# A change to a kernel

A Trainium2 kernel in Tile for eight cores. Each change is traced through the code before it is run; then its result is given, and at the end why.

## The inputs

From the reference program:

~~~python
kernel_name = 'mk_flamingo_gated_d1_seqx_r4_33381a'
~~~

The reference program's inputs, by name, type and shape, before any split over the cores:

~~~text
x: bfloat16 [8, 512, 256]
ctx_1024: bfloat16 [8, 512, 256]
g_xattn: bfloat16 [1]
g_ffn: bfloat16 [1]
L0_xattn_Wq: bfloat16 [256, 256]
L0_xattn_bq: bfloat16 [256]
L0_xattn_Wk: bfloat16 [256, 256]
L0_xattn_bk: bfloat16 [256]
L0_xattn_Wv: bfloat16 [256, 256]
L0_xattn_bv: bfloat16 [256]
L0_xattn_Wo: bfloat16 [256, 256]
L0_xattn_bo: bfloat16 [256]
L0_ffn_gate_w: bfloat16 [8, 256]
L0_ffn_gate_b: bfloat16 [8]
L0_ffn_expert_w: bfloat16 [8, 256, 256]
L0_ffn_expert_b: bfloat16 [8, 256]
~~~

## The kernel

This version passes the check below.

~~~python
import heapq
from contextlib import ExitStack
import concourse.bass as bass
import concourse.tile as tile
from concourse import mybir
from concourse.libnrt import ArmIdentity, get_dma_mask_from_physical
BF = mybir.dt.bfloat16
F32 = mybir.dt.float32
I32 = mybir.dt.int32
U32 = mybir.dt.uint32
ACTF = mybir.ActivationFunctionType
ALU = mybir.AluOpType
AX = mybir.AxisListType
ARMS = 256
GROUPS = [list(range(8))]
def input_shard_spec():
    b = ("core_a", "core_b", "hbm")
    return {"x": (b, None, None), "ctx_1024": (b, None, None)}
def kernel(tc, ins, outs):
    with ExitStack() as es:
        Kernel(tc, ins, outs, es).build()
HOP = {"P": 200, "A": 230, "V": 140, "G": 100, "D": 0}
class Op:
    def __init__(self, name, eng, ns, deps, fn, takes=0, frees=(), at=0):
        self.name, self.eng, self.ns, self.deps, self.fn = name, eng, ns, deps, fn
        self.takes, self.frees, self.at = takes, frees, at
        self.rank = 0
def list_schedule(ops, banks):
    by = {o.name: o for o in ops}
    for o in reversed(ops):
        if o.name.startswith("mo1.") and "mo0.%d" % (int(o.name[4:]) + 1) in by:
            nxt = by["mo0.%d" % (int(o.name[4:]) + 1)]
            o.rank = max(o.rank, nxt.rank + nxt.ns + 1500)
        for d in o.deps:
            p = by[d]
            p.rank = max(p.rank, o.rank + o.ns + HOP[p.eng])
    end, free_at, todo, order, now = {}, {}, list(ops), [], 0
    held = 0
    releases = []
    while todo:
        while releases and releases[0][0] <= now:
            held -= heapq.heappop(releases)[1]
        started = False
        for eng in {o.eng for o in todo}:
            if free_at.get(eng, 0) > now:
                continue
            ready = [o for o in todo if o.eng == eng and o.at <= now and held + o.takes <= banks
                     and all(d in end and end[d] + HOP[by[d].eng] - (60 if by[d].eng == eng else 0) * (eng != "P")
                             - (HOP["P"] if by[d].eng == eng == "P" else 0) <= now for d in o.deps)]
            if not ready:
                continue
            o = max(ready, key=lambda o: o.rank)
            todo.remove(o)
            order.append((now, o))
            end[o.name] = now + o.ns
            free_at[eng] = now + o.ns
            held += o.takes
            for f in o.frees:
                heapq.heappush(releases, (now + o.ns, f))
            started = True
        if not started:
            now += 10
    return order
class Kernel:
    def __init__(self, tc, ins, outs, es):
        self.tc, self.nc, self.ins, self.out = tc, tc.nc, ins, outs[0]
        self.cst = es.enter_context(tc.tile_pool(name="cst", bufs=1))
        self.wrk = es.enter_context(tc.tile_pool(name="wrk", bufs=4))
        self.psum = es.enter_context(tc.tile_pool(name="psum", bufs=BANKS, space=bass.MemoryType.PSUM))
        self.junk = es.enter_context(tc.tile_pool(name="junk", bufs=1, space=bass.MemoryType.PSUM))
        self.ops = []
        self.tmp = {}
    def const(self, name, shape, dtype=BF):
        tile_ = self.cst.tile(shape, dtype, name=name)
        setattr(self, name, tile_)
        return tile_
    def bank(self, key, shape, dtype=F32):
        self.tmp[key] = self.psum.tile(shape, dtype, name="ps")
        return self.tmp[key]
    def work(self, key, shape, dtype=BF):
        self.tmp[key] = self.wrk.tile(shape, dtype, name=key.split(".")[0])
        return self.tmp[key]
    def op(self, name, eng, ns, deps, fn, **kw):
        self.ops.append(Op(name, eng, ns, deps, fn, **kw))
    def build(self):
        tc, nc = self.tc, self.nc
        E = mybir.EngineType
        with tc.manual_schedule(engines={E.PE, E.Activation, E.DVE, E.Pool, E.SP}):
            self.loads()
            self.prepare_ops()
            for t in range(4):
                self.tile_ops(t)
            for at in (*FORCED, *range(*FILL)):
                self.op("fill.%d" % at, "P", 250, (), self.filler, at=at)
                self.ops[-1].rank = 10**6 * (at in FORCED)
            order = list_schedule(self.ops, BANKS)
            cc, es = None, ExitStack()
            with es:
                for now, o in order:
                    if o.eng == "D":
                        if cc is None:
                            cc = es.enter_context(
                                tc.collective(replica_groups=GROUPS, shared_outs=[self.recv[:]], sems=4))
                        o.fn(cc)
                    else:
                        o.fn()
    def filler(self):
        self.nc.tensor.matmul(out=self.pw[:], lhsT=self.warm[:, 0:128], rhs=self.warm[:], start=True, stop=True)
    def send(self, cc, t):
        nc, out = self.nc, self.out
        send_tile(self.tc, cc, t, self.recv, self.y)
        nc.sync.dma_start(out=out[0, 128 * t:128 * t + 128, :], in_=self.y[:, t])
        nc.sync.dma_start(out=out[1:8, 128 * t:128 * t + 128, :].rearrange("r p d -> p r d"),
                          in_=self.recv[:, t, 1:8])
    def loads(self):
        nc, ins, const = self.nc, self.ins, self.const
        V, S, P, T = nc.vector, nc.scalar, nc.gpsimd, nc.tensor
        x_sb = const("x_sb", [128, 4, 256])
        for h, eng in enumerate((nc.sync, S)):
            eng.dma_start(out=x_sb[:, 2 * h:2 * h + 2],
                          in_=ins["x"][0, 256 * h:256 * h + 256].rearrange("(t p) d -> p t d", p=128))
        cT = const("cT", [128, 2, 512])
        nc.sync.dma_start_transpose(out=cT[:], in_=ins["ctx_1024"][0])
        self.wt = {}
        for n in ("k", "q", "v", "o"):
            self.wt[n] = const("wt_" + n, [128, 2, 256])
            nc.sync.dma_start_transpose(out=self.wt[n][:], in_=ins["L0_xattn_W" + n][:, :])
        ewT = const("ewT", [128, 2, 8, 256])
        for e in range(0, 8, 2):
            nc.sync.dma_start_transpose(
                out=ewT[:, :, e:e + 2, :].rearrange("p c e o -> p c (e o)"),
                in_=ins["L0_ffn_expert_w"][e:e + 2].rearrange("e o h -> (e o) h"))
        ident = const("ident", [128, 128])
        V.memset(ident[:], 0.0)
        P.affine_select(out=ident[:], in_=ident[:], pattern=[[-1, 128]], compare_op=ALU.not_equal,
                        fill=1.0, base=0, channel_multiplier=1)
        warm = const("warm", [128, 512])
        V.memset(warm[:], 0.0)
        ones = const("ones", [1, 128])
        V.memset(ones[:], 1.0)
        gcol, bqc, bvc = const("gcol", [128, 2]), const("bqc", [128, 2]), const("bvc", [128, 2])
        rows, gw_sb, eb_sb = const("rows", [1, 264]), const("gw_sb", [8, 256]), const("eb_sb", [8, 256])
        pmi, pmb, pm = const("pmi", [128, 1], I32), const("pmb", [128, 1], I32), const("pm", [128, 2], F32)
        P.iota(pmi[:], pattern=[[0, 1]], base=0, channel_multiplier=1)
        iot = const("iot", [128, 2, 8], U32)
        P.iota(iot[:], pattern=[[0, 2], [1, 8]], base=0, channel_multiplier=0)
        with nc.allow_non_contiguous_dma("bias vectors as columns"):
            P.dma_start(out=bqc[:], in_=ins["L0_xattn_bq"][:].rearrange("(c p) -> p c", p=128))
            S.dma_start(out=bvc[:], in_=ins["L0_xattn_bv"][:].rearrange("(c p) -> p c", p=128))
            P.dma_start(out=gcol[:, 0:1], in_=ins["g_xattn"][:].partition_broadcast(128))
            P.dma_start(out=gcol[:, 1:2], in_=ins["g_ffn"][:].partition_broadcast(128))
        P.dma_start(out=rows[:, 0:256], in_=ins["L0_xattn_bo"][None, :])
        mask = const("mask", [128, 64])
        V.memset(mask[:], 1.0)
        nhalf = const("nhalf", [128, 2], F32)
        V.memset(nhalf[:], -0.5)
        V.tensor_scalar(out=pmb[:], in0=pmi[:], scalar1=4, scalar2=1, op0=ALU.logical_shift_right, op1=ALU.bitwise_and)
        V.tensor_scalar(out=pm[:, 1:2], in0=pmb[:], scalar1=0.25, scalar2=None, op0=ALU.mult)
        V.tensor_scalar(out=pm[:, 0:1], in0=pmb[:], scalar1=-0.25, scalar2=0.25, op0=ALU.mult, op1=ALU.add)
        kT = const("kT", [128, 2, 576])
        V.memset(kT[:, :, 0:64], 0.0)
        vxo, vxe = const("vxo", [128, 4, 16, 17]), const("vxe", [128, 4, 16, 17])
        V.memset(vxo[:, :, :, 16:17], 1.0)
        V.memset(vxe[0:64, 0, :, :], 0.0)
        const("recv", [128, 4, 8, 256])
        const("xT", [128, 2, 512])
        const("qx", [128, 2, 2, 512])
        const("y", [128, 4, 256])
        const("tg", [128, 2], F32)
        const("bqm", [128, 2, 2], F32)
        const("mv1", [128, 4, 2], F32)
        const("rs1", [128, 4], F32)
        const("brow", [1, 256])
        const("wto", [128, 2, 256])
        const("gwt", [128, 2, 8])
        S.activation(out=self.tg[:, 0:1], in_=nhalf[:, 0:1], func=ACTF.Exp)
        self.pw = self.junk.tile([128, 512], F32, name="pw")
        for _ in range(8):
            self.filler()
    def prepare_ops(self):
        nc, op, tmp = self.nc, self.op, self.tmp
        V, S, P, T = nc.vector, nc.scalar, nc.gpsimd, nc.tensor
        x_sb, mv, rs = self.x_sb, self.mv1, self.rs1
        for h in range(2):
            for t in (2 * h, 2 * h + 1):
                def bn(t=t):
                    st = self.work("st1.%d" % t, [128, 6], F32)
                    V.bn_stats(out=st[:], in_=x_sb[:, t])
                def ag(t=t):
                    V.bn_aggr(out=mv[:, t], in_=tmp["st1.%d" % t][:])
                op("bn1.%d" % t, "V", 335, (), bn, at=2700 + 350 * h)
                op("ag1.%d" % t, "V", 75, ("bn1.%d" % t,), ag)
            def ad(h=h):
                V.tensor_scalar(out=rs[:, 2 * h:2 * h + 2], in0=mv[:, 2 * h:2 * h + 2, 1], scalar1=1e-5, scalar2=None,
                                op0=ALU.add)
            def pw(h=h):
                P.tensor_tensor(out=rs[:, 2 * h:2 * h + 2], in0=rs[:, 2 * h:2 * h + 2], in1=self.nhalf[:], op=ALU.pow)
            op("ad1.%d" % h, "V", 70, ("ag1.%d" % (2 * h), "ag1.%d" % (2 * h + 1)), ad)
            op("pw1.%d" % h, "G", 664, ("ad1.%d" % h,), pw)
            for t in (2 * h, 2 * h + 1):
                def xn(t=t):
                    o = self.work("xn.%d" % t, [128, 256])
                    V.tensor_scalar(out=o[:], in0=x_sb[:, t], scalar1=mv[:, t, 0:1], scalar2=rs[:, t:t + 1],
                                    op0=ALU.subtract, op1=ALU.mult)
                def tr(t=t):
                    self.transposes("pxt.%d" % t, tmp["xn.%d" % t])
                def cp(t=t):
                    S.copy(out=self.xT[:, :, 128 * t:128 * t + 128], in_=tmp["pxt.%d" % t][:])
                op("xn1.%d" % t, "V", 256, ("pw1.%d" % h,), xn)
                op("tr1.%d" % t, "P", 120, ("xn1.%d" % t,), tr, takes=1)
                op("cp1.%d" % t, "A", 264, ("tr1.%d" % t,), cp, frees=(1,))
        for co in range(2):
            def km(co=co):
                pk = self.bank("pk.%d" % co, [128, 512])
                for ci in range(2):
                    T.matmul(out=pk[:], lhsT=self.wt["k"][:, ci, 128 * co:128 * co + 128], rhs=self.cT[:, ci, :],
                             start=(ci == 0), stop=(ci == 1))
            def kc(co=co):
                S.copy(out=self.kT[:, co, 64:576], in_=tmp["pk.%d" % co][:])
            op("km.%d" % co, "P", 640, (), km, takes=1, at=4700)
            op("kc.%d" % co, "A", 478, ("km.%d" % co,), kc, frees=(1,))
        def bqm():
            for r in range(2):
                V.tensor_scalar(out=self.bqm[:, r, :], in0=self.bqc[:], scalar1=self.pm[:, r:r + 1], scalar2=None,
                                op0=ALU.mult)
        op("bqm", "V", 260, (), bqm, at=4300)
        for h in range(2):
            hs = slice(256 * h, 256 * h + 256)
            for co in range(2):
                def qm(h=h, hs=hs, co=co):
                    pq = self.bank("pq.%d%d" % (h, co), [128, 256])
                    for ci in range(2):
                        T.matmul(out=pq[:], lhsT=self.wt["q"][:, ci, 128 * co:128 * co + 128], rhs=self.xT[:, ci, hs],
                                 start=(ci == 0), stop=(ci == 1))
                def qa(h=h, hs=hs, co=co):
                    pq = tmp["pq.%d%d" % (h, co)]
                    for r in range(2):
                        out, sc, bi = self.qx[:, co, r, hs], self.pm[:, r:r + 1], self.bqm[:, r, co:co + 1]
                        if co == 0:
                            S.activation(out=out, in_=pq[:], func=ACTF.Identity, scale=sc, bias=bi)
                        else:
                            V.tensor_scalar(out=out, in0=pq[:], scalar1=sc, scalar2=bi, op0=ALU.mult, op1=ALU.add)
                op("qm.%d%d" % (h, co), "P", 250, ("cp1.%d" % (2 * h), "cp1.%d" % (2 * h + 1)), qm, takes=1, at=5900)
                op("qa.%d%d" % (h, co), "A" if co == 0 else "V", 900, ("qm.%d%d" % (h, co), "bqm"), qa, frees=(1,))
        for m in range(4):
            def vm(m=m):
                pv = self.bank("pv.%d" % m, [128, 256])
                for ci in range(2):
                    T.matmul(out=pv[:], lhsT=self.cT[:, ci, 128 * m:128 * m + 128], rhs=self.wt["v"][:, ci, :],
                             start=(ci == 0), stop=(ci == 1))
            def vc(m=m):
                V.tensor_copy(out=self.vxo[:, m, :, 0:16], in_=tmp["pv.%d" % m][:].rearrange("p (h d) -> p h d", h=16))
            op("vm.%d" % m, "P", 250, (), vm, takes=1, at=6900)
            op("vc.%d" % m, "V", 335, ("vm.%d" % m,), vc, frees=(1,))
        for h in range(2):
            def shift(h=h):
                a, b = 2 * h, 2 * h + 2
                P.dma_start(out=self.vxe[64:128, a:b], in_=self.vxo[0:64, a:b])
                lo, hi = (0, 1) if h == 0 else (1, 3)
                P.dma_start(out=self.vxe[0:64, lo + 1:hi + 1], in_=self.vxo[64:128, lo:hi])
            op("vs.%d" % h, "G", 1000, ("vc.%d" % (2 * h), "vc.%d" % (2 * h + 1)), shift)
        def masks():
            mask = self.mask
            P.affine_select(out=mask[0:64, :], in_=mask[0:64, :], pattern=[[-1, 64]], compare_op=ALU.is_ge,
                            fill=0.0, base=0, channel_multiplier=1)
            P.affine_select(out=mask[64:128, :], in_=mask[64:128, :], pattern=[[1, 64]], compare_op=ALU.is_ge,
                            fill=0.0, base=0, channel_multiplier=-1)
        def late_dma():
            P.dma_start(out=self.gw_sb[:], in_=self.ins["L0_ffn_gate_w"][:, :])
            P.dma_start(out=self.rows[:, 256:264], in_=self.ins["L0_ffn_gate_b"][None, :])
            P.dma_start(out=self.eb_sb[:], in_=self.ins["L0_ffn_expert_b"][:, :])
        op("masks", "G", 370, ("pw1.1",), masks)
        op("late", "G", 1500, ("vs.1",), late_dma)
        for t in range(4):
            for r in range(0, 8, 2):
                def clear(t=t, r=r):
                    P.memset(self.recv[:, t, r:r + 2].rearrange("p r d -> p (r d)").bitcast(F32), 0.0)
                op("clear.%d%d" % (t, r), "G", 241, ("late",), clear)
        def brow_m():
            pc = self.bank("pc", [1, 256])
            for r in range(2):
                T.matmul(out=pc[:], lhsT=self.bvc[:, r:r + 1], rhs=self.wt["o"][:, r, :], start=(r == 0), stop=False)
            T.matmul(out=pc[:], lhsT=self.ones[:, 0:1], rhs=self.rows[:, 0:256], start=False, stop=True)
        def brow_c():
            V.tensor_scalar(out=self.brow[:], in0=tmp["pc"][:], scalar1=self.tg[0:1, 0:1], scalar2=None, op0=ALU.mult)
            V.tensor_scalar(out=self.wto[:], in0=self.wt["o"][:], scalar1=self.tg[:, 0:1], scalar2=None, op0=ALU.mult)
        def gw_m():
            pg = self.bank("pg", [128, 2, 8], BF)
            for c in range(2):
                T.transpose(out=pg[:, c, :], in_=self.gw_sb[:, 128 * c:128 * c + 128], identity=self.ident[0:8, 0:8])
        def gw_c():
            V.tensor_copy(out=self.gwt[:], in_=tmp["pg"][:])
        def tanh():
            S.activation(out=self.tg[:], in_=self.gcol[:], func=ACTF.Tanh)
        op("tanh", "A", 95, (), tanh, at=4800)
        op("brm", "P", 400, (), brow_m, takes=1, at=8200)
        op("brc", "V", 680, ("brm", "tanh"), brow_c, frees=(1,))
        op("gwm", "P", 100, ("late",), gw_m, takes=1, at=13500)
        op("gwc", "V", 80, ("gwm",), gw_c, frees=(1,))
    def transposes(self, key, src):
        p = self.bank(key, [128, 2, 128], BF)
        for c in range(2):
            self.nc.tensor.transpose(out=p[:, c, :], in_=src[:, 128 * c:128 * c + 128], identity=self.ident[:])
    def tile_ops(self, t):
        nc, tmp = self.nc, self.tmp
        V, S, P, T = nc.vector, nc.scalar, nc.gpsimd, nc.tensor
        k = lambda s: "%s.%d" % (s, t)
        h = t // 2
        def op(name, eng, ns, deps, fn, **kw):
            self.op(k(name), eng, ns, tuple(d[1:] if d[0] == "@" else d if "." in d else k(d) for d in deps), fn, **kw)
        for j in range(4):
            def sm(j=j):
                ps = self.bank(k("s%d" % j), [128, 2, 2, 2, 64])
                for hg in range(2):
                    for b in range(2):
                        w = 2 * t + b
                        T.matmul(out=ps[:, hg, b], lhsT=self.kT[32 * j:32 * j + 32, hg, 64 * w:64 * w + 128],
                                 rhs=self.qx[32 * j:32 * j + 32, hg, :, 64 * w:64 * w + 64], start=True, stop=True)
            def ex(j=j):
                pT = self.work(k("pT%d" % j), [128, 2, 2, 2, 64])
                S.activation(out=pT[:], in_=tmp[k("s%d" % j)][:], func=ACTF.Exp)
            def mk(j=j):
                pv = tmp[k("pT%d" % j)][:].rearrange("p g b r q -> p (g b r) q")
                eng = P if (t, j) in POOL_MASKS else V
                eng.tensor_tensor(out=pv, in0=pv, in1=self.mask[:].unsqueeze(1).broadcast_to([128, 8, 64]),
                                  op=ALU.mult)
            op("sm%d" % j, "P", 290, ("qa.%d0" % h, "qa.%d1" % h, "kc.0", "kc.1"), sm, takes=1)
            op("ex%d" % j, "A", 478, ("sm%d" % j,), ex, frees=(1,))
            if (t, j) in POOL_MASKS:
                op("mk%d" % j, "G", 1107, ("ex%d" % j, "@masks"), mk)
            else:
                op("mk%d" % j, "V", 335, ("ex%d" % j, "@masks"), mk)
        def av():
            po = self.bank(k("po"), [128, 2, 10, 17])
            for h8 in range(8):
                j, r = divmod(h8, 2)
                for b in (1, 0):
                    vx = self.vxo if b else self.vxe
                    for hg in range(2):
                        n = 3 if hg == 0 or h8 < 6 else 8 - h8
                        T.matmul(out=po[64 * hg:64 * hg + 64, b, h8:h8 + n, :].rearrange("p h d -> p (h d)"),
                                 lhsT=tmp[k("pT%d" % j)][:, hg, b, r, :],
                                 rhs=vx[:, t, 8 * hg + h8:8 * hg + h8 + n, :].rearrange("p h d -> p (h d)"),
                                 start=True, stop=True)
        def rd():
            V.reciprocal(out=self.work(k("rd"), [128, 2, 8, 1], F32)[:], in_=tmp[k("po")][:, :, 0:8, 16:17])
        def on():
            V.tensor_tensor(out=self.work(k("on"), [128, 2, 8, 16])[:], in0=tmp[k("po")][:, :, 0:8, 0:16],
                            in1=tmp[k("rd")][:].broadcast_to([128, 2, 8, 16]), op=ALU.mult)
        op("av", "P", 1000, ("mk0", "mk1", "mk2", "mk3", "vs.%d" % h), av, takes=1)
        op("rd", "V", 165, ("av",), rd)
        op("on", "V", 335, ("rd",), on, frees=(1,))
        def to():
            pot = self.bank(k("pot"), [128, 2, 2, 64], BF)
            for b in range(2):
                T.transpose(out=pot[:, b].rearrange("p r q -> p (r q)"),
                            in_=tmp[k("on")][:, b].rearrange("p a d -> p (a d)"), identity=self.ident[:])
        def oc():
            oT = self.work(k("oT"), [128, 2, 2, 64])
            S.copy(out=oT[:].rearrange("p r b q -> p b r q"), in_=tmp[k("pot")][:])
        op("to", "P", 120, ("on",), to, takes=1)
        op("oc", "A", 264, ("to",), oc, frees=(1,))
        def wo():
            pa = self.bank(k("pa"), [128, 256])
            T.matmul(out=pa[:], lhsT=self.ident[:], rhs=self.x_sb[:, t, :], start=True, stop=False)
            T.matmul(out=pa[:], lhsT=self.ones[:, :], rhs=self.brow[:], start=False, stop=False)
            for r in range(2):
                T.matmul(out=pa[:], lhsT=tmp[k("oT")][:, r].rearrange("p b q -> p (b q)"), rhs=self.wto[:, r, :],
                         start=False, stop=(r == 1))
        def bn():
            V.bn_stats(out=self.work(k("st"), [128, 6], F32)[:], in_=tmp[k("pa")][:])
        def xc():
            S.copy(out=self.work(k("x1"), [128, 256], F32)[:], in_=tmp[k("pa")][:])
        def ag():
            V.bn_aggr(out=self.work(k("mv"), [128, 2], F32)[:], in_=tmp[k("st")][:])
        def ad():
            V.tensor_scalar(out=self.work(k("rs"), [128, 1], F32)[:], in0=tmp[k("mv")][:, 1:2], scalar1=1e-5,
                            scalar2=None, op0=ALU.add)
        def pw():
            P.tensor_tensor(out=tmp[k("rs")][:], in0=tmp[k("rs")][:], in1=self.nhalf[:, 0:1], op=ALU.pow)
        def xn():
            V.tensor_scalar(out=self.work(k("xn"), [128, 256])[:], in0=tmp[k("x1")][:], scalar1=tmp[k("mv")][:, 0:1],
                            scalar2=tmp[k("rs")][:], op0=ALU.subtract, op1=ALU.mult)
        op("wo", "P", 500, ("oc", "@brc"), wo, takes=1)
        op("bn", "V", 335, ("wo",), bn)
        op("xc", "A", 264, ("bn",), xc, frees=(1,))
        op("ag", "V", 75, ("bn",), ag)
        op("ad", "V", 70, ("ag",), ad)
        op("pw", "G", 505, ("ad",), pw)
        op("xn", "V", 323, ("pw", "xc"), xn)
        def tx():
            self.transposes(k("px"), tmp[k("xn")])
        def tc_():
            S.copy(out=self.work(k("xT2"), [128, 2, 128])[:], in_=tmp[k("px")][:])
        op("tx", "P", 120, ("xn",), tx, takes=1)
        op("tc", "A", 264, ("tx",), tc_, frees=(1,))
        def lg():
            pl = self.bank(k("pl"), [128, 8])
            for c in range(2):
                T.matmul(out=pl[:], lhsT=tmp[k("xT2")][:, c, :], rhs=self.gwt[:, c, :], start=(c == 0), stop=False)
            T.matmul(out=pl[:], lhsT=self.ones[:, :], rhs=self.rows[:, 256:264], start=False, stop=True)
        def nm():
            pl = tmp[k("pl")]
            V.tensor_reduce(out=self.work(k("nm"), [128, 1], F32)[:], in_=pl[:], axis=AX.X, op=ALU.max, negate=True)
            V.max(out=self.work(k("m8"), [128, 8], F32)[:], in_=pl[:])
        def mi():
            V.max_index(out=self.work(k("i8"), [128, 8], U32)[:], in_max=tmp[k("m8")][:], in_values=tmp[k("pl")][:])
        def ex():
            self.work(k("sx"), [128, 1], F32)
            S.activation(out=self.work(k("ex"), [128, 8], F32)[:], in_=tmp[k("pl")][:], func=ACTF.Exp,
                         bias=tmp[k("nm")][:], accum_out=tmp[k("sx")][:])
        def oh():
            V.tensor_tensor(out=self.work(k("oh"), [128, 2, 8], F32)[:], in0=self.iot[:],
                            in1=tmp[k("i8")][:, 0:2].unsqueeze(2).broadcast_to([128, 2, 8]), op=ALU.is_equal)
        def mm():
            V.tensor_tensor(out=self.work(k("mk"), [128, 8], F32)[:], in0=tmp[k("oh")][:, 0], in1=tmp[k("oh")][:, 1],
                            op=ALU.add)
        def rc():
            V.reciprocal(out=tmp[k("sx")][:], in_=tmp[k("sx")][:])
        def gt():
            V.scalar_tensor_tensor(out=self.work(k("gt"), [128, 8])[:], in0=tmp[k("ex")][:], scalar=tmp[k("sx")][:],
                                   in1=tmp[k("mk")][:], op0=ALU.mult, op1=ALU.mult)
        op("lg", "P", 150, ("tc", "@gwc"), lg, takes=1)
        op("nm", "V", 150, ("lg",), nm)
        op("mi", "V", 77, ("nm",), mi)
        op("exg", "A", 250, ("mi",), ex, frees=(1,))
        op("oh", "V", 85, ("mi",), oh)
        op("mm", "V", 77, ("oh",), mm)
        op("rc", "V", 75, ("exg",), rc)
        op("gt", "V", 138, ("rc", "mm"), gt)
        for q in range(2):
            def gb(q=q):
                pgb = self.bank(k("pgb%d" % q), [128, 4, 128])
                for e in range(4):
                    T.matmul(out=pgb[:, e, :], lhsT=tmp[k("gt")][:, 4 * q + e:4 * q + e + 1].broadcast_to([128, 128]),
                             rhs=self.ident[:], start=True, stop=True)
            def gc(q=q):
                S.copy(out=self.work(k("gbc%d" % q), [128, 4, 128])[:], in_=tmp[k("pgb%d" % q)][:])
            def xs(q=q):
                V.tensor_tensor(out=self.work(k("xs%d" % q), [128, 2, 4, 128])[:],
                                in0=tmp[k("gbc%d" % q)][:].unsqueeze(1).broadcast_to([128, 2, 4, 128]),
                                in1=tmp[k("xT2")][:].unsqueeze(2).broadcast_to([128, 2, 4, 128]), op=ALU.mult)
            op("gb%d" % q, "P", 260, ("gt",), gb, takes=1)
            op("gc%d" % q, "A", 478, ("gb%d" % q,), gc, frees=(1,))
            op("xs%d" % q, "V", 602, ("gc%d" % q,), xs)
        def gm():
            pgt = self.bank(k("pgt"), [8, 128])
            T.matmul(out=pgt[:], lhsT=tmp[k("gt")][:], rhs=self.ident[:], start=True, stop=True)
        def gtc():
            S.copy(out=self.work(k("gT"), [8, 128])[:], in_=tmp[k("pgt")][:])
        op("gm", "P", 70, ("gt",), gm, takes=1)
        op("gtc", "A", 158, ("gm",), gtc, frees=(1,))
        def mo(q):
            if q == 0:
                pm = self.bank(k("pm"), [128, 256])
            pm = tmp[k("pm")]
            for e in range(4 * q, 4 * q + 4):
                for c in range(2):
                    T.matmul(out=pm[:], lhsT=tmp[k("xs%d" % q)][:, c, e % 4, :], rhs=self.ewT[:, c, e, :],
                             start=(q == 0 and e == 0 and c == 0), stop=False)
            if q == 1:
                T.matmul(out=pm[:], lhsT=tmp[k("gT")][:], rhs=self.eb_sb[:], start=False, stop=True)
        def yy():
            V.scalar_tensor_tensor(out=self.y[:, t, :], in0=tmp[k("pm")][:], scalar=self.tg[:, 1:2],
                                   in1=tmp[k("x1")][:], op0=ALU.mult, op1=ALU.add)
        op("mo0", "P", 1000, ("xs0",), lambda: mo(0), takes=1)
        op("mo1", "P", 1130, ("xs1", "mo0", "gtc"), lambda: mo(1))
        op("y", "V", 396, ("mo1",), yy, frees=(1,))
        op("send", "D", 600, ("y",), lambda cc: self.send(cc, t))
BANKS = 7
POOL_MASKS = ((1, 3), (2, 3), (3, 3))
FORCED = (9850, 10150, 10450, 11050, 12150, 12650, 13150, 13650)
FILL = (14000, 24000, 1000)
def send_tile(tc, cc, t, recv, y_sb):
    where = {(k // 128, ArmIdentity(k, n=ARMS).logical): ArmIdentity(k, n=ARMS).pa for k in range(ARMS)}
    for arm in tc.SwitchCoreId([mybir.EngineType.Pool], n=ARMS):
        me = arm.logical % 8
        if me == 0:
            cc.wait_entry_barrier(synchronizes=[recv[:, t]])
            inc = 0
            for r in range(1, 8):
                inc += engines(where[int(arm) // 128, arm.logical + r], arm.pa).bit_count()
            cc.wait_inc(cc.sems[t], inc, acquire=[recv[:, t]])
        else:
            root = where[int(arm) // 128, arm.logical - me]
            assert root.rid == arm.pa.rid
            cc.remote_dma(recv[:, t, me, :], y_sb[:, t, :], remote_sem=cc.sems[t], pid=root.pnc,
                          routing_id=root.rid, dma_engine_mask=engines(arm.pa, root))
def engines(src, dst):
    return get_dma_mask_from_physical(src.phys, dst.phys)
~~~

## The check

Each version is built for the chip and then run in the instruction-level simulator with its race detector on. The run must end, and the outputs must be finite and agree with the reference within bounds. A version can fail by a data race, a semaphore race, a deadlock, NaN or inf, wrong values, a read of memory that it has not written, or a refusal by the build. The simulator fills memory that was never written with NaN and refuses most reads of bytes that still belong to an earlier tile. Tile gives a tile its slot at its first write; tiles of one tag take their slots in the order in which the code first writes them, while other ready work may be reordered; a deadlock over slots is found when the kernel is built. The race detector takes semaphore waits and drains, with what follows from them, as order. Queue order serves between TensorE's matmuls and transposes, except in the row-tile case below; on another engine it does not order a compute instruction's write after an earlier compute instruction's read, whatever the distance. It also counts as data races, when nothing orders them, two engines on one PSUM bank and 32-partition quadrant, reads included; two matmuls from different row tiles of one tiling mode into one bank and quadrant; and two Pool instructions in which different Q7 cores both read or both write the same 16 partitions, the cores being counted from each operand's start partition. A wait on an engine's compute instruction covers its earlier compute instructions. Most reads of SBUF or PSUM bytes last written under another tensor's name are refused, padding included.

## Change 1, to the kernel above

~~~diff
--- before.py
+++ after.py
@@ -19,7 +19,7 @@
 def kernel(tc, ins, outs):
     with ExitStack() as es:
         Kernel(tc, ins, outs, es).build()
-HOP = {"P": 200, "A": 230, "V": 140, "G": 100, "D": 0}
+HOP = {"X": 0, "P": 200, "A": 230, "V": 140, "G": 100, "D": 0}
 class Op:
     def __init__(self, name, eng, ns, deps, fn, takes=0, frees=(), at=0):
         self.name, self.eng, self.ns, self.deps, self.fn = name, eng, ns, deps, fn
@@ -28,9 +28,9 @@
 def list_schedule(ops, banks):
     by = {o.name: o for o in ops}
     for o in reversed(ops):
-        if o.name.startswith("mo1.") and "mo0.%d" % (int(o.name[4:]) + 1) in by:
+        if o.name.startswith("mo3.") and "mo0.%d" % (int(o.name[4:]) + 1) in by:
             nxt = by["mo0.%d" % (int(o.name[4:]) + 1)]
-            o.rank = max(o.rank, nxt.rank + nxt.ns + 1500)
+            o.rank = max(o.rank, nxt.rank + nxt.ns)
         for d in o.deps:
             p = by[d]
             p.rank = max(p.rank, o.rank + o.ns + HOP[p.eng])
@@ -157,6 +157,14 @@
         V.tensor_scalar(out=pmb[:], in0=pmi[:], scalar1=4, scalar2=1, op0=ALU.logical_shift_right, op1=ALU.bitwise_and)
         V.tensor_scalar(out=pm[:, 1:2], in0=pmb[:], scalar1=0.25, scalar2=None, op0=ALU.mult)
         V.tensor_scalar(out=pm[:, 0:1], in0=pmb[:], scalar1=-0.25, scalar2=0.25, op0=ALU.mult, op1=ALU.add)
+        heads, hi, ph = const("heads", [128, 3, 32]), const("hi", [128, 32], F32), const("ph", [128, 2], F32)
+        P.iota(hi[:], pattern=[[1, 32]], base=0, channel_multiplier=0, allow_small_or_imprecise_dtypes=True)
+        V.tensor_scalar(out=pmb[:], in0=pmi[:], scalar1=4, scalar2=None, op0=ALU.logical_shift_right)
+        V.tensor_copy(out=ph[:, 0:1], in_=pmb[:])
+        V.tensor_scalar(out=heads[:, 0, :], in0=hi[:], scalar1=ph[:, 0:1], scalar2=64.0, op0=ALU.is_equal, op1=ALU.mult)
+        V.tensor_scalar(out=heads[:, 1, :], in0=hi[:], scalar1=ph[:, 0:1], scalar2=None, op0=ALU.is_equal)
+        V.memset(heads[:, 2, :], 1.0)
+        const("hide", [64, 2, 128], F32)
         kT = const("kT", [128, 2, 576])
         V.memset(kT[:, :, 0:64], 0.0)
         vxo, vxe = const("vxo", [128, 4, 16, 17]), const("vxe", [128, 4, 16, 17])
@@ -269,6 +277,17 @@
             P.dma_start(out=self.gw_sb[:], in_=self.ins["L0_ffn_gate_w"][:, :])
             P.dma_start(out=self.rows[:, 256:264], in_=self.ins["L0_ffn_gate_b"][None, :])
             P.dma_start(out=self.eb_sb[:], in_=self.ins["L0_ffn_expert_b"][:, :])
+        def hides():
+            hide = self.hide
+            P.memset(hide[:], 0.0)
+            P.memset(hide[:, 1, 0:64], -3e38)
+            for z in range(2):
+                if z == 0:
+                    P.affine_select(out=hide[:, z, 0:64], in_=hide[:, z, 0:64], pattern=[[1, 64]],
+                                    compare_op=ALU.is_ge, fill=-3e38, base=0, channel_multiplier=-1)
+                P.affine_select(out=hide[:, z, 64:128], in_=hide[:, z, 64:128], pattern=[[-1, 64]],
+                                compare_op=ALU.is_ge, fill=-3e38, base=0, channel_multiplier=1)
+        op("hides", "G", 700, ("late",), hides)
         op("masks", "G", 370, ("pw1.1",), masks)
         op("late", "G", 1500, ("vs.1",), late_dma)
         for t in range(4):
@@ -276,6 +295,47 @@
                 def clear(t=t, r=r):
                     P.memset(self.recv[:, t, r:r + 2].rearrange("p r d -> p (r d)").bitcast(F32), 0.0)
                 op("clear.%d%d" % (t, r), "G", 241, ("late",), clear)
+        sqk, sqq = self.const("sqk", [128, 2, 512]), self.const("sqq", [128, 2, 2, 512])
+        for g in range(2):
+            def sq_k(g=g):
+                kk = self.kT[:, g, 64:576]
+                P.tensor_tensor(out=sqk[:, g], in0=kk, in1=kk, op=ALU.mult)
+            op("sqk.%d" % g, "G", 1060, ("kc.%d" % g,), sq_k, at=12000)
+            for r in range(2):
+                def sq_q(g=g, r=r):
+                    qq = self.qx[:, g, r]
+                    P.tensor_tensor(out=sqq[:, g, r], in0=qq, in1=qq, op=ALU.mult)
+                op("sqq.%d%d" % (g, r), "G", 1060, ("qa.0%d" % g, "qa.1%d" % g), sq_q, at=12000)
+        def norm(i):
+            if i == 0:
+                self.bank("norms", [128, 512])
+            out = tmp["norms"][32 * i:32 * i + 32]
+            if i < 2:
+                for r in range(2):
+                    T.matmul(out=out, lhsT=self.heads[:, 0, :], rhs=sqq[:, i, r], start=(r == 0), stop=(r == 1))
+            else:
+                T.matmul(out=out, lhsT=self.heads[:, 1, :], rhs=sqk[:, i - 2], start=True, stop=True)
+        for i in range(4):
+            deps = ("sqq.%d0" % i, "sqq.%d1" % i) if i < 2 else ("sqk.%d" % (i - 2),)
+            deps += ("norm.%d" % (i - 1),) if i else ()
+            op("norm.%d" % i, "P", 630 if i < 2 else 370, deps, lambda i=i: norm(i), takes=int(i == 0))
+        def big():
+            m = self.const("nmax", [128, 1], F32)
+            V.tensor_reduce(out=m[:], in_=tmp["norms"][:], axis=AX.X, op=ALU.max)
+            V.tensor_scalar(out=self.const("over", [128, 1])[:], in0=m[:], scalar1=512.0, scalar2=None, op0=ALU.is_gt)
+        def cnt():
+            T.matmul(out=self.bank("cnt", [1, 1])[:], lhsT=self.over[:], rhs=self.heads[:, 2, 0:1], start=True, stop=True)
+        def cnc():
+            V.tensor_copy(out=self.const("count", [1, 1], I32)[:], in_=tmp["cnt"][:])
+        def flag(cc=None):
+            E = mybir.EngineType
+            _, (self.unsafe,) = nc.values_load_multi_w_load_instructions(
+                self.count[0:1, 0:1], engines=(E.PE, E.Activation, E.DVE, E.Pool), min_val=0, max_val=128,
+                skip_runtime_bounds_check_because="a sum of 128 flags")
+        op("big", "V", 820, ("norm.3",), big, frees=(1,))
+        op("cnt", "P", 60, ("big",), cnt, takes=1)
+        op("cnc", "V", 70, ("cnt",), cnc, frees=(1,))
+        op("flag", "X", 400, ("cnc",), flag)
         def brow_m():
             pc = self.bank("pc", [1, 256])
             for r in range(2):
@@ -302,7 +362,8 @@
         for c in range(2):
             self.nc.tensor.transpose(out=p[:, c, :], in_=src[:, 128 * c:128 * c + 128], identity=self.ident[:])
     def tile_ops(self, t):
-        nc, tmp = self.nc, self.tmp
+        tc, nc, tmp = self.tc, self.nc, self.tmp
+        tail = []
         V, S, P, T = nc.vector, nc.scalar, nc.gpsimd, nc.tensor
         k = lambda s: "%s.%d" % (s, t)
         h = t // 2
@@ -405,7 +466,7 @@
             V.max(out=self.work(k("m8"), [128, 8], F32)[:], in_=pl[:])
         def mi():
             V.max_index(out=self.work(k("i8"), [128, 8], U32)[:], in_max=tmp[k("m8")][:], in_values=tmp[k("pl")][:])
-        def ex():
+        def ex_():
             self.work(k("sx"), [128, 1], F32)
             S.activation(out=self.work(k("ex"), [128, 8], F32)[:], in_=tmp[k("pl")][:], func=ACTF.Exp,
                          bias=tmp[k("nm")][:], accum_out=tmp[k("sx")][:])
@@ -423,7 +484,7 @@
         op("lg", "P", 150, ("tc", "@gwc"), lg, takes=1)
         op("nm", "V", 150, ("lg",), nm)
         op("mi", "V", 77, ("nm",), mi)
-        op("exg", "A", 250, ("mi",), ex, frees=(1,))
+        op("exg", "A", 250, ("mi",), ex_, frees=(1,))
         op("oh", "V", 85, ("mi",), oh)
         op("mm", "V", 77, ("oh",), mm)
         op("rc", "V", 75, ("exg",), rc)
@@ -443,6 +504,7 @@
             op("gb%d" % q, "P", 260, ("gt",), gb, takes=1)
             op("gc%d" % q, "A", 478, ("gb%d" % q,), gc, frees=(1,))
             op("xs%d" % q, "V", 602, ("gc%d" % q,), xs)
+            tail.extend((gb, gc, xs))
         def gm():
             pgt = self.bank(k("pgt"), [8, 128])
             T.matmul(out=pgt[:], lhsT=tmp[k("gt")][:], rhs=self.ident[:], start=True, stop=True)
@@ -452,21 +514,72 @@
         op("gtc", "A", 158, ("gm",), gtc, frees=(1,))
         def mo(q):
             if q == 0:
-                pm = self.bank(k("pm"), [128, 256])
+                self.bank(k("pm"), [128, 256])
             pm = tmp[k("pm")]
-            for e in range(4 * q, 4 * q + 4):
+            for e in (2 * q, 2 * q + 1):
                 for c in range(2):
-                    T.matmul(out=pm[:], lhsT=tmp[k("xs%d" % q)][:, c, e % 4, :], rhs=self.ewT[:, c, e, :],
-                             start=(q == 0 and e == 0 and c == 0), stop=False)
-            if q == 1:
+                    T.matmul(out=pm[:], lhsT=tmp[k("xs%d" % (q // 2))][:, c, e % 4, :], rhs=self.ewT[:, c, e, :],
+                             start=(e == 0 and c == 0), stop=False)
+            if q == 3:
                 T.matmul(out=pm[:], lhsT=tmp[k("gT")][:], rhs=self.eb_sb[:], start=False, stop=True)
         def yy():
             V.scalar_tensor_tensor(out=self.y[:, t, :], in0=tmp[k("pm")][:], scalar=self.tg[:, 1:2],
                                    in1=tmp[k("x1")][:], op0=ALU.mult, op1=ALU.add)
-        op("mo0", "P", 1000, ("xs0",), lambda: mo(0), takes=1)
-        op("mo1", "P", 1130, ("xs1", "mo0", "gtc"), lambda: mo(1))
-        op("y", "V", 396, ("mo1",), yy, frees=(1,))
-        op("send", "D", 600, ("y",), lambda cc: self.send(cc, t))
+        for q in range(4):
+            deps = ("xs%d" % (q // 2),) + (("mo%d" % (q - 1),) if q else ()) + (("gtc",) if q == 3 else ())
+            op("mo%d" % q, "P", 525 + 131 * (q == 3), deps, lambda q=q: mo(q), takes=int(q == 0))
+        op("y", "V", 396, ("mo3",), yy, frees=(1,))
+        def send(cc):
+            with tc.If(self.unsafe != 0):
+                self.slow_attention(t)
+                for f in (to, oc, wo, bn, xc, ag, ad, pw, xn, tx, tc_, lg, nm, mi, ex_, oh, mm, rc, gt):
+                    f()
+                for f in tail:
+                    f()
+                gm()
+                gtc()
+                for q in range(4):
+                    mo(q)
+                yy()
+            self.send(cc, t)
+        op("send", "D", 50, ("y", "@flag"), send, takes=2, frees=(2,))
+    def slow_attention(self, t):
+        nc, tmp = self.nc, self.tmp
+        V, S, P, T = nc.vector, nc.scalar, nc.gpsimd, nc.tensor
+        on = self.work("on.%d" % t, [128, 2, 8, 16])
+        for b in range(2):
+            w = 2 * t + b
+            vx = self.vxo if b else self.vxe
+            po = self.bank("slow_po", [128, 8, 16])
+            for j in range(4):
+                ps = self.bank("slow", [64, 2, 2, 128])
+                for hg in range(2):
+                    for r in range(2):
+                        T.matmul(out=ps[:, hg, r], lhsT=self.qx[32 * j:32 * j + 32, hg, r, 64 * w:64 * w + 64],
+                                 rhs=self.kT[32 * j:32 * j + 32, hg, 64 * w:64 * w + 128], start=True, stop=True)
+                pv = ps[:].rearrange("q g r k -> q (g r) k")
+                s = self.work("slow_s", [64, 4, 128], F32)
+                st = self.work("slow_st", [64, 4], F32)
+                bc = st[:].unsqueeze(2).broadcast_to([64, 4, 128])
+                V.tensor_tensor(out=s[:], in0=pv, in1=self.hide[:, int(w == 0)].unsqueeze(1).broadcast_to([64, 4, 128]),
+                                op=ALU.add)
+                V.tensor_reduce(out=st[:], in_=s[:], axis=AX.X, op=ALU.max, negate=True)
+                V.tensor_tensor(out=s[:], in0=s[:], in1=bc, op=ALU.add)
+                S.activation(out=s[:], in_=s[:], func=ACTF.Exp)
+                V.tensor_reduce(out=st[:], in_=s[:], axis=AX.X, op=ALU.add)
+                V.reciprocal(out=st[:], in_=st[:])
+                p = self.work("slow_p", [64, 4, 128])
+                V.tensor_tensor(out=p[:], in0=s[:], in1=bc, op=ALU.mult)
+                pt = self.bank("slow", [128, 4, 64], BF)
+                for g in range(4):
+                    T.transpose(out=pt[:, g], in_=p[:, g], identity=self.ident[0:64, 0:64])
+                pts = self.work("slow_pt", [128, 4, 64])
+                S.copy(out=pts[:], in_=pt[:])
+                for hg in range(2):
+                    for r in range(2):
+                        T.matmul(out=po[64 * hg:64 * hg + 64, 2 * j + r, :], lhsT=pts[:, 2 * hg + r],
+                                 rhs=vx[:, t, 8 * hg + 2 * j + r, 0:16], start=True, stop=True)
+            V.tensor_copy(out=on[:, b], in_=po[:])
 BANKS = 7
 POOL_MASKS = ((1, 3), (2, 3), (3, 3))
 FORCED = (9850, 10150, 10450, 11050, 12150, 12650, 13150, 13650)
~~~

### Trace

1. Hunks in order.
 - `HOP` gains `"X"`. The rank hint now pairs `mo3.t` with `mo0.(t+1)`.
 - `loads` adds `heads`, `hi`, `ph`, `hide` and rewrites `pmb`.
 - `hides` is a Pool op filling `hide` [64,2,128].
 - `sqk`/`sqq` are Pool squares. The `norm` matmuls share one bank `norms`; then come `big`, `cnt`, `cnc` and `flag` (registers on four engines).
 - `ex` becomes `ex_`; `tail` collects closures; `mo` is split into four.
 - `send` wraps a `tc.If` slow path with `takes=2`. `slow_attention` is new, with tags `slow_s`, `slow_st`, `slow_p`, `slow_pt` and banks under `ps`.

2. `loads`. `pmb` is first `(p>>4)&1`, read by the two `pm` lines. It is then rewritten as `p>>4` on the same Vector queue, with dependencies tracked by tile, and copied to `ph[:, 0:1]`. `heads[p,0,c]` is 64 where `c == p>>4`, `heads[p,1,c]` is 1 there, and `heads[:, 2, :]` is all ones. Every column of `heads` is written. `ph` column 1 is neither written nor read. `pm` was computed before the rewrite, so the 0.25 scales stand.

3. Do the squares read finished data? `qa.%d%d` is named (h, co). `sqq.g r` reads `self.qx[:, g, r]`, all 512 columns, so it needs h=0 and h=1 for co=g; its deps are `"qa.0%d" % g, "qa.1%d" % g`. `sqk.g` reads `kT[:, g, 64:576]`, written by `kc.g`. Operands are SBUF and start at partition 0, so each Q7 core stays on its own 16 partitions. Pool touches no PSUM here.

4. `norm`. For i=0, output partitions 0..31 and two matmuls with start then stop; i=1 takes 32..63; i=2 takes 64..95 with one matmul; i=3 takes 96..127. Each has K=128, M=32, N=512 fp32, which is 2 KiB, one bank. Could one `start=True` wipe another group? The Trainium skill's PSUM page limits the cleared region to the bank times the quadrants written, and each i owns one quadrant. All four use the whole row span, so no two row tiles meet; the groups are also chained `norm.0` to `norm.3`. `big` reads all 128x512, every row having been written (columns of `heads` above 7 give zero rows). `norms` is taken at i=0 and freed by `big`.

5. `cnt` is [128,1] by [128,1] into [1,1]; `cnc` converts to int32; `flag` loads it on PE, Activation, DVE and Pool. The threshold: 64·|q/4|² = 4|q|² ≤ 512 and |k|² ≤ 512 bound a score by 11.3·22.6/4 ≈ 64, safe for exp. Ordinary inputs should leave the count at 0. The body of `values_load_multi_w_load_instructions` is left out; nothing printed contradicts the call.

6. The `mo` split. q=0 does e=0,1 from `xs0`; q=1 does e=2,3 from `xs0`; q=2 does e=4,5 from `xs1` with `e % 4` = 0,1; q=3 does e=6,7 and then the bias with `stop=True`. `start` holds only at e=0, c=0. Each has `mo(q-1)` as a dep and q=3 adds `gtc`. The bank is taken at `mo0` and freed by `y`, which depends on `mo3`. The sum is unchanged.

7. Names in `send`. `tc` is now bound to `self.tc`, while the transpose copy is `tc_`. `bn`, `xn`, `pw` and `tx` are the tile's own functions. The attention `ex(j)` is not in the list; `ex_` is. `tail` holds `gb, gc, xs` for q=0, then q=1, each with a default `q`. The inner `send` calls `self.send(cc, t)`, the method. All names resolve.

8. PSUM slots in the `If`. At emission, `held + 2 <= 7`, so at most five banks belong to tiles with readers still to come. `slow_attention` holds `po` plus one of `ps` or `pt`: the `ps` reader is the first `V.tensor_tensor`, emitted before `pt`'s first write. Later `pot`, `pa`, `px`, `pl`, `pgb`, `pgt` and `pm` come one at a time. Two suffice, and `junk` keeps the eighth bank.

9. Work slots, four per tag. Can `x1` run out? At `send.t`, `y.t` has been emitted, and through `mo3`, `gtc` and `xs1` every reader of tile t's work tiles too. At most three other tiles hold a slot, leaving one for the new `x1`. `xn`, `gt`, `xT2` and `gbc` follow the same count. The slow tags are private, with four slots each. Slot starvation is not found.

10. Shapes on the slow path. `ps` [64,2,2,128] fp32 is 2 KiB. The K=32 matmuls give M=64, N=128. The transposes take [64,128] with `ident[0:64, 0:64]` into bf16. `po[64*hg...]` is [64,16] from K=128. One PSUM input per Vector instruction. `hide[:, 0]` keeps kk ≥ q in the first half and kk ≤ q in the second, as `masks` does; `hide[:, 1]` hides the first half for window 0.

11. Is `hide` written before the slow path is built? `send` has no dep on `hides`. `hides` needs only `late` and sits before the clears in the op list, so it wins rank-0 ties. After the last square, the chain to `flag` still costs about 370+820+60+70+400 plus hops, near 2500 ns. Pool has only brief `pw` or mask work in that gap, so `hides` is placed well ahead of the first `send`.

12. The squares outrank the `clear` ops (rank 0) and cost 6·1060 = 6360 ns on Pool, so clears move later. Sixteen clears take 3856 ns. Clears for t=0 come first and need about 964 ns, inside the same gap. Some clears of t=2,3 might now be emitted after the collective is opened by `send.0`. Does this race with a remote write? Each `send_tile` names only `recv[:, t]`, with `synchronizes=[recv[:, t]]`, and the clears of slice t have low indices relative to `y.t`. Where the collective's ready signal is issued is left out, so no failure follows, but it is the least certain place.

13. The `If` writes `self.y[:, t]` on Vector, and the DMAs and remote DMA that read it come after in `self.send`. Tile generates the waits. SP is not among the flag's engines and no SP instruction is inside the block. New space is about 25 KiB per partition (`sqq` 4, `sqk` 2, `slow_s` 8, `slow_p` 4, others small), far from a limit.

14. Weighing: no certain fault appears. The riskiest new access is the late `clear` of `recv` beside the collective; next is the conditional block's slots, closed by `takes=2`. A pass is forecast, with some doubt over the unseen collective and branch code.

Verdict before the run: it passes the check (chance of passing: 64 in 100).

### Result

The version deadlocked.

~~~text
concourse.bass_interp.DeadlockException: Deadlock detected!
Tile ps_908 (needed by I-905, BassTileConditionalBlock from kernel.py::533) is waiting for a slot of tag 'ps' (without tag= or offset=, a tile's tag is its name) of pool 'psum' (bufs=7); only 2 of that tag's slots are held (by ps_843, ps_888), but this control-flow block can't start until as many are free as its body uses.
If the tiles on a line above must be live at the same time, raise bufs= for their tag or give some of them another tag.
Core 0, ins I-1206, BassTileSwitchBlock from kernel.py::589 deadlocked waiting for instruction I-1205, InstTensorScalarPtr from kernel.py::526 to complete in instruction I-1206
Core 0, ins I-1206, BassTileSwitchBlock from kernel.py::589 deadlocked waiting for instruction I-905, BassTileConditionalBlock from kernel.py::533 to start in instruction I-1206
Core 0, ins I-1495, InstDMACopy from kernel.py::112 deadlocked waiting for instruction I-1205, InstTensorScalarPtr from kernel.py::526 to complete in instruction I-1495
Core 0, ins I-1496, InstDMACopy from kernel.py::113 deadlocked waiting for instruction I-1457, InstRemoteWaitInc from kernel.py::596 to complete in instruction I-1496
Core 0, ins I-1496, InstDMACopy from kernel.py::113 deadlocked waiting for instruction I-1262, InstRemoteWaitInc from kernel.py::596 to complete in instruction I-1496
Core 0, ins I-1496, InstDMACopy from kernels/ti
~~~

## Trying a fix

The message says that tile `ps_908`, needed by the conditional block I-905, waits for a slot of `ps`: with `bufs=7` only `ps_843` and `ps_888` are held, yet the block cannot start until its whole use is free. Five free banks are thus too few, so the body is charged at least six. The body writes many `ps` tiles, 16 for `ps` and `pt` alone; that the charge is all seven is likely. `takes=2` lets `send` be emitted with up to five banks held. Their last readers come after the block in the ordered engine streams, and the block waits for them: a cycle. Step 8 counted only simultaneous tiles. One repair lets every earlier bank's last reader precede the block. Reserving `BANKS` at `send` does this without splitting the pool. The message is cut at its end.

~~~diff
--- before.py
+++ after.py
@@ -543,5 +543,5 @@
                 yy()
             self.send(cc, t)
-        op("send", "D", 50, ("y", "@flag"), send, takes=2, frees=(2,))
+        op("send", "D", 50, ("y", "@flag"), send, takes=BANKS, frees=(BANKS,))
     def slow_attention(self, t):
         nc, tmp = self.nc, self.tmp
~~~

`held + 7 <= 7` admits `send` only when `held` is 0, after every freeing op has been emitted, so no open `ps` tile needs work behind the block. The listing still ends: other ops do not wait for `send`. Sends may gather near the end, where fewer work tiles are held and all clears are likelier to be done. The remaining risk is a fault behind this one, in the unseen branch or collective code. Chance of passing: 76 in 100.

The patched version passed the check.

The run confirms that a `send` admitted with no bank held lets the blocks start; the patched version was not run on a chip. It does not show whether a body needs six slots or seven. The patch cures the fault, at the price that each `send` waits for a moment with `held` at 0. "other ops do not wait for `send`" is false: none depends on it, but ops with `takes=1` wait out its modelled 50 ns.

## Why change 1 failed

The rule comes from the message: a control-flow block starts only when as many slots of a tag are free as its body uses. A body here writes 26 `ps` tiles: 18 in `slow_attention`, two `slow_po` among them, and 8 in the replayed tail. Before the change there was no `tc.If`: each bank was asked for singly, after `list_schedule` had placed an earlier holder's freeing op, and `send` needed none.

On a chip. The build stops while the instructions are being ordered, so no program exists and nothing reaches a chip.

The trace in hindsight. Step 8 went wrong. It argued "`po` plus one of `ps` or `pt`" and concluded "Two suffice", counting how many banks are live at once in straight-line order. It assumed that the block takes and returns slots one by one, which was never checked.

The printed code makes the body one `tc.If`, and it calls `bank` far more often than `BANKS = 7`. Step 8 itself allowed five outside tiles "with readers still to come". Those two facts should have raised the question of what the block must hold on entry. Step 14 repeated the error with "closed by `takes=2`".

Step 13's "about 25 KiB" is also high: `sqq` 4, `sqk` 2, `slow_s` 8, `slow_p` 4, `hide` 1 and `slow_pt` 2 give about 21 KiB, harmless here.

The late `clear` that step 12 distrusted is not what failed. The patched version keeps those lines, though a later `send` may move the opening of the collective behind more of them, so the pass does not test that doubt alone.

To carry over. When a conditional block is added under a hand-made order, count every pool tile its body writes per tag, not only those live together (a body that writes more tiles than the tag has slots may need all of the slots free), and compare that with the slots left by tiles whose readers come after the block.
